# A change to a kernel

A Trainium2 kernel in Tile. Each change is traced through the code before it is run; then its result is given, and at the end why.

## The inputs

From the reference program:

~~~python
kernel_name = 'mk_adaln_d1_jaxref_r4_6d898b'
~~~

The reference program's inputs, by name, type and shape:

~~~text
L0_attn_x: float32 [2, 2048, 256]
L0_attn_qkv_w: float32 [768, 256]
L0_attn_qkv_b: float32 [768]
L0_attn_proj_w: float32 [256, 256]
L0_attn_proj_b: float32 [256]
L0_ffn_gate_w: float32 [8, 256]
L0_ffn_gate_b: float32 [8]
L0_ffn_expert_bias: float32 [8]
L0_ffn_w1: float32 [8, 256, 1024]
L0_ffn_b1: float32 [8, 1024]
L0_ffn_w2: float32 [8, 1024, 256]
L0_ffn_b2: float32 [8, 256]
L0_c: float32 [2, 256]
L0_wmod: float32 [256, 1536]
~~~

## The kernel

This version passes the check below.

~~~python
from contextlib import ExitStack
import numpy as np
import concourse.bass as bass
import concourse.tile as tile
from concourse import mybir
from concourse.bass import ds, ts
from concourse.masks import make_identity
from concourse._compat import with_exitstack
F32 = mybir.dt.float32
F32R = mybir.dt.float32r
I32 = mybir.dt.int32
AF = mybir.ActivationFunctionType
ALU = mybir.AluOpType
AX = mybir.AxisListType
NOSYNC = mybir.DependencyInfo(mybir.DependencyClass.NoSync, mybir.DependencyReason.DATA)
PSUM = bass.MemoryType.PSUM
DRAM = bass.MemoryType.DRAM
P = 128
B, N, C = 2, 2048, 256
H, D = 16, 16
NC2 = C // P
QB = 512
NQB = N // QB
TB = QB // P
NKT = N // P
NG = 4
KD = D + 1
KS = 3 * D
E, FF = 8, 1024
NF = FF // P
NTOK = B * N
NTT = NTOK // P
NEARLY = NTOK - 2 * QB
SOME = NEARLY // P - E + 1
SOME_PAIRS = -(-(SOME - E) // 2)
PAIRS = -(-(NTT - SOME - E) // 2)
SINGLES = NTT + E - 1 - SOME - 2 * PAIRS
W1ROW = NC2 * FF + NF
W2ROW = NF * C + C
NOBODY = 2.0 * NTOK
EPS = 1e-5
SCALE = D**-0.5
LEAD = 20
@with_exitstack
def adaln_block_kernel(ctx: ExitStack, tc: tile.TileContext, d: dict, out: bass.AP):
    nc = tc.nc
    def dram(shape, name):
        return dpool.tile(shape, F32, tag=name, name=name)
    dpool = ctx.enter_context(tc.tile_pool(name="scratch", bufs=1, space=DRAM))
    kd = [dram([H, 2, D // 2, 2, N], f"kd{b}") for b in range(B)]
    qd = [dram([H, 2, D // 2, 2, N], f"qd{b}") for b in range(B)]
    vd = [dram([NG, P, NKT, 4 * KD], f"vd{b}") for b in range(B)]
    hx = [dram([n, 2 * C], f"hx{n}") for n in (NEARLY, NTOK)]
    perm = dram([E * NTOK, 1], "perm")
    const = ctx.enter_context(tc.tile_pool(name="const", bufs=1))
    def ctile(shape, name, dtype=F32, pool=const):
        return pool.tile(shape, dtype, tag=name, name=name)
    cT = ctile([P, NC2, B], "cT")
    nc.sync.dma_start(out=cT, in_=d["cT"])
    ident = ctile([P, P], "ident")
    make_identity(nc, ident)
    mhalf = ctile([P, TB], "mhalf")
    nc.gpsimd.memset(mhalf, -0.5)
    xsrc = d["x"].rearrange("(i t p) c -> i p t c", t=TB, p=P)
    mods = ctile([P, 2, NC2, B], "mods")
    sb_row = [ctile([P, C], f"sb{b}") for b in range(B)]
    cb_row = [ctile([P, C], f"cb{b}") for b in range(B)]
    gapb = [ctile([P, C], f"gapb{b}") for b in range(B)]
    gb0 = ctile([P, C], "gb0")
    gbd = ctile([P, C], "gbd")
    cum = ctile([P, E], "cum")
    nc.gpsimd.memset(cum, 0.0)
    gw = ctile([P, NC2, E], "gw")
    gbias = ctile([P, 2, E], "gbias")
    ebase = ctile([P, E], "ebase")
    tri = ctile([P, P], "tri")
    ones = ctile([P, P], "ones")
    nc.gpsimd.memset(ones, 1.0)
    tokid = ctile([P, NTT], "tokid")
    rev = ctile([P, E], "rev")
    ap_ = ctx.enter_context(tc.tile_pool(name="attn_w", bufs=1))
    wk1 = ctx.enter_context(tc.tile_pool(name="work1", bufs=1))
    wk2 = ctx.enter_context(tc.tile_pool(name="work2", bufs=2))
    wk3 = ctx.enter_context(tc.tile_pool(name="work3", bufs=3))
    wk4 = ctx.enter_context(tc.tile_pool(name="work4", bufs=4))
    ptp = ctx.enter_context(tc.tile_pool(name="pt", bufs=8))
    ps_s = ctx.enter_context(tc.tile_pool(name="ps_s", bufs=3, space=PSUM))
    ps_m = ctx.enter_context(tc.tile_pool(name="ps_m", bufs=3, space=PSUM))
    ps_av = ctx.enter_context(tc.tile_pool(name="ps_av", bufs=1, space=PSUM))
    ps_w = ctx.enter_context(tc.tile_pool(name="ps_w", bufs=1, space=PSUM))
    prep = ExitStack()
    pr1 = prep.enter_context(tc.tile_pool(name="prep1", bufs=1))
    pr2 = prep.enter_context(tc.tile_pool(name="prep2", bufs=2))
    pr4 = prep.enter_context(tc.tile_pool(name="prep4", bufs=4))
    def atile(shape, name, dtype=F32):
        return ap_.tile(shape, dtype, tag=name, name=name)
    start_turn = [0]
    starting = [True]
    def wtile(name, shape=(P, QB)):
        if starting[0]:
            start_turn[0] += 1
            pool, tag = ((ps_w, "w"), (ps_s, "s"), (ps_m, "m"))[start_turn[0] % 3]
        else:
            pool, tag = ps_w, "w"
        return pool.tile(list(shape), F32, tag=tag, name=name)
    av = ps_av.tile([P, QB], F32, tag="av", name="av")
    nc.vector.memset(av, 0.0)
    def ptile(shape, name):
        return pr1.tile(shape, F32, tag=name, name=name)
    wqk = ptile([P, NC2, 4, P], "wqk")
    bqk = ptile([P, 4], "bqk")
    wv = ptile([P, NC2, C], "wv")
    vtmp = ptile([P, NG, TB, 4, KD], "vtmp")
    pwg = [atile([P, NC2, C], f"pwg{b}") for b in range(B)]
    kst = [atile([P, 2, N], f"kst{i}", F32R) for i in range(2)]
    vst = [atile([P, NKT, 4, KD], f"vst{i}") for i in range(2)]
    qst = [atile([P, 2, 2, QB], f"qst{i}", F32R) for i in range(3)]
    nmx = atile([P, P], "nmx")
    for i in range(3):
        if i < 2:
            (nc.gpsimd if i else nc.vector).memset(kst[i].bitcast(F32), 1.0)
        nc.gpsimd.memset(qst[i].bitcast(F32), 0.0)
    nc.gpsimd.memset(vtmp[:, :, :, :, D:KD].rearrange("p g t j o -> p (g t) (j o)"), 1.0)
    nc.gpsimd.memset(nmx, 0.0)
    wcol = wk1.tile([P, NC2, 2 * C], F32, tag="T", name="wcol")
    wsrc = d["wmod"].rearrange("(k p) m -> p k m", p=P)
    nc.scalar.dma_start(out=wcol, in_=wsrc[:, :, 0 : 2 * C])
    xin, css = {}, {}
    def load_x(i, key):
        xin[key] = wk3.tile([P, TB, C], F32, tag="x", name="x")
        nc.sync.dma_start(out=xin[key], in_=xsrc[i])
    def load_cs(blk):
        css[blk] = pr2.tile([P, 2, QB], F32, tag="cs", name="cs")
        nc.sync.dma_start(out=css[blk], in_=d["cs"][:, :, ts(blk, QB)])
    load_x(0, ("x", 0))
    nc.scalar.dma_start(out=wqk, in_=d["wqk"])
    nc.scalar.dma_start(out=bqk, in_=d["bqk"])
    load_cs(0)
    load_x(1, ("x", 1))
    nc.scalar.dma_start(out=wv, in_=d["wv"])
    load_cs(1)
    load_x(2, ("x", 2))
    load_x(3, ("x", 3))
    sc = ctile([P, NC2, B], "sc")
    nc.scalar.activation(sc, cT, AF.Exp, scale=-1.0)
    nc.vector.tensor_scalar_add(sc, sc, 1.0)
    nc.vector.reciprocal(sc, sc)
    nc.vector.tensor_mul(sc, cT, sc)
    pm = wtile("pm", (P, 2, NC2, B))
    for i in range(2):
        for ch in range(NC2):
            for k in range(NC2):
                nc.tensor.matmul(
                    pm[:, i, ch, :], wcol[:, k, ds(i * C + ch * P, P)], sc[:, k, :],
                    start=(k == 0), stop=(k == NC2 - 1),
                )
    nc.vector.tensor_copy(mods[:, 0], pm[:, 0])
    nc.vector.tensor_scalar_add(mods[:, 1], pm[:, 1], 1.0)
    def mod_rows():
        wrow = wk1.tile([P, NC2, 4 * C], F32, tag="dd", name="wrow")
        nc.sync.dma_start(out=wrow, in_=wsrc[:, :, 2 * C :])
        pw = wk1.tile([P, NC2, C], F32, tag="ot", name="pw")
        nc.sync.dma_start(out=pw, in_=d["pw"])
        pb = ptile([P, C], "pb")
        nc.sync.dma_start(out=pb, in_=d["pb"].partition_broadcast(P))
        vbT = ptile([P, NC2], "vbT")
        nc.sync.dma_start(out=vbT, in_=d["vbT"])
        scb = wk1.tile([P, NC2, B, P], F32, tag="T", name="scb")
        nc.gpsimd.tensor_copy(scb, sc.unsqueeze(3).to_broadcast([P, NC2, B, P]))
        vbb = ptile([P, NC2, P], "vbb")
        nc.gpsimd.tensor_copy(vbb, vbT.unsqueeze(2).to_broadcast([P, NC2, P]))
        for dst, name in ((gw, "gw"), (tri, "tri"), (tokid, "tokid")):
            nc.sync.dma_start(out=dst, in_=d[name])
        for dst, name in ((ebase, "ebase"), (rev, "rev")):
            nc.sync.dma_start(out=dst, in_=d[name].partition_broadcast(P))
        nc.sync.dma_start(out=gbias[:, 0, :], in_=d["gate_b"].partition_broadcast(P))
        nc.sync.dma_start(out=gbias[:, 1, :], in_=d["expert_bias"].partition_broadcast(P))
        yield
        for b in range(B):
            for kind in range(4):
                pg = wtile("pg", (P, C))
                for k in range(NC2):
                    nc.tensor.matmul(
                        pg, scb[:, k, b, :], wrow[:, k, ts(kind, C)],
                        start=(k == 0), stop=(k == NC2 - 1),
                    )
                if kind in (0, 3):
                    g = ptile([P, C], "g") if kind == 0 else (gb0, gbd)[b]
                    sgn = ptile([P, C], "sgn")
                    mag = ptile([P, C], "mag")
                    nc.vector.tensor_copy(g, pg)
                    nc.vector.tensor_scalar(sgn, g, 0.0, 2.0, ALU.is_ge, ALU.mult)
                    nc.vector.tensor_scalar_add(sgn, sgn, -1.0)
                    nc.vector.tensor_scalar(mag, g, -1.0, None, ALU.mult)
                    nc.vector.tensor_tensor(mag, mag, g, ALU.max)
                    nc.vector.tensor_scalar(mag, mag, 0.25, None, ALU.max)
                    nc.vector.tensor_mul(g, sgn, mag)
                    if kind == 0:
                        nc.gpsimd.tensor_tensor(
                            pwg[b], pw, g.unsqueeze(1).to_broadcast([P, NC2, C]), ALU.mult
                        )
                        nc.gpsimd.tensor_tensor(gapb[b], pb, g, ALU.mult)
                        yield
                        pv = wtile("pv", (P, C))
                        for k in range(NC2):
                            nc.tensor.matmul(
                                pv, vbb[:, k, :], pwg[b][:, k, :],
                                start=(k == 0), stop=(k == NC2 - 1),
                            )
                        nc.vector.tensor_tensor(gapb[b], gapb[b], pv, ALU.add)
                elif kind == 1:
                    nc.vector.tensor_copy(sb_row[b], pg)
                else:
                    nc.vector.tensor_scalar_add(cb_row[b], pg, 1.0)
                yield
        nc.gpsimd.tensor_tensor(gbd, gbd, gb0, ALU.subtract)
        nobody = ptile([P, E * NTT], "sgn")
        nc.gpsimd.memset(nobody, NOBODY)
        nc.sync.dma_start(out=perm.rearrange("(p r) o -> p (r o)", p=P), in_=nobody)
    scattered = {}
    def scatter(key, **args):
        one = nc.gpsimd.indirect_dma_start(**args).ins
        for other in scattered.setdefault(key, []):
            tc.declare_no_dep(one, other, reason="different rows")
        scattered[key].append(one)
    def stats(src):
        st = wk2.tile([P, TB, 6], F32, tag="st", name="st")
        mv = wk2.tile([P, TB, 2], F32, tag="mv", name="mv")
        rstd = wk2.tile([P, TB], F32, tag="rstd", name="rstd")
        shift = wk2.tile([P, TB], F32, tag="shift", name="shift")
        for t in range(TB):
            nc.vector.bn_stats(st[:, t, :], src(t))
            nc.vector.bn_aggr(mv[:, t, :], st[:, t, :])
            yield
        nc.gpsimd.tensor_scalar(rstd, mv[:, :, 1], EPS, None, ALU.add)
        nc.gpsimd.tensor_tensor(rstd, rstd, mhalf, ALU.pow)
        nc.vector.scalar_tensor_tensor(
            shift, mv[:, :, 0], -1.0, rstd, ALU.mult, ALU.mult
        )
        yield
        return shift, rstd
    def hat(eng, dst, src, shift, rstd, t):
        if eng is nc.scalar:
            eng.activation(
                dst, src, AF.Identity, bias=shift[:, t : t + 1], scale=rstd[:, t : t + 1]
            )
        else:
            eng.tensor_scalar(
                dst, src, rstd[:, t : t + 1], shift[:, t : t + 1], ALU.mult, ALU.add
            )
    def layernorm1(b, key, h, engines):
        x = xin.pop(key)
        shift, rstd = yield from stats(lambda t: x[:, t, :])
        for t in range(TB):
            hat(engines[t], x[:, t, :], x[:, t, :], shift, rstd, t)
            if t % 2:
                yield
        yield
        for ch in range(NC2):
            p = wtile("ln_t")
            for t in range(TB):
                nc.tensor.transpose(p[:, ts(t, P)], x[:, t, ts(ch, P)], ident)
            nc.scalar.activation(
                h[:, ch, :], p, AF.Identity,
                bias=mods[:, 0, ch, b : b + 1], scale=mods[:, 1, ch, b : b + 1],
            )
            yield
    def rope(h, kind, blk, dst):
        cs = css[blk]
        parts = []
        for eo in range(2):
            p = wtile("qk")
            for k in range(NC2):
                nc.tensor.matmul(
                    p, wqk[:, k, 2 * kind + eo, :], h[:, k, :],
                    start=(k == 0), stop=(k == NC2 - 1),
                )
            t = pr2.tile([P, 2, QB], F32, tag=f"t{eo}", name="t")
            for trig in range(2):
                nc.vector.scalar_tensor_tensor(
                    t[:, trig, :], p, bqk[:, 2 * kind + eo : 2 * kind + eo + 1], cs[:, trig, :],
                    ALU.add, ALU.mult,
                )
            parts.append(t)
            yield
        r, o = parts
        nc.gpsimd.tensor_tensor(r[:, 0, :], r[:, 0, :], o[:, 1, :], ALU.subtract)
        nc.gpsimd.tensor_tensor(r[:, 1, :], r[:, 1, :], o[:, 0, :], ALU.add)
        yield
        hi = pr2.tile([P, 2, QB], F32R, tag="hi", name="hi")
        nc.scalar.copy(hi, r)
        yield
        nc.gpsimd.tensor_tensor(r, r, hi.bitcast(F32), ALU.subtract)
        for l, part in enumerate((hi.bitcast(F32), r)):
            nc.sync.dma_start(out=dst[:, l, :, :, ts(blk, QB)], in_=part)
            yield
    def values(b, h, blk):
        for half in range(2):
            p = wtile("v", (P, 2, C))
            for t in range(2):
                for k in range(NC2):
                    nc.tensor.matmul(
                        p[:, t, :], h[:, k, ts(2 * half + t, P)], wv[:, k, :],
                        start=(k == 0), stop=(k == NC2 - 1),
                    )
            for t in range(2):
                nc.scalar.copy(
                    vtmp[:, :, 2 * half + t, :, 0:D],
                    p[:, t, :].rearrange("p (g j d) -> p g j d", g=NG, j=4),
                )
            yield
        nc.sync.dma_start(
            out=vd[b][:, :, ts(blk, TB), :].rearrange("g p t c -> p g (t c)"),
            in_=vtmp.rearrange("p g t j d -> p g (t j d)"),
        )
        yield
    def load_k(b, g, cols=slice(0, N)):
        k = kst[(b * NG + g) % 2]
        for j in range(2):
            s = kd[b].rearrange("h l d e n -> h l (d e) n")[4 * g + j : 4 * g + 4 : 2, :, :, cols]
            for i, l in enumerate((0, 0, 1)):
                (nc.scalar if starting[0] and j else nc.sync).dma_start(
                    out=k[ds(64 * j + D * i, D), :, cols].bitcast(F32),
                    in_=s[:, l].rearrange("p e n -> e p n"),
                )
    def load_v(b, g):
        nc.sync.dma_start(
            out=vst[(b * NG + g) % 2].rearrange("p t j d -> p t (j d)"), in_=vd[b][g]
        )
    def load_q(u):
        b, g, qb = units[u]
        for j in range(2):
            s = qd[b].rearrange("h l d e n -> h l (d e) n")[
                4 * g + j : 4 * g + 4 : 2, :, :, ts(qb, QB)
            ]
            for i, l in enumerate((0, 1, 0)):
                (nc.scalar if starting[0] and j else nc.sync).dma_start(
                    out=qst[u % 3][ds(64 * j + D * i, D), j].bitcast(F32),
                    in_=s[:, l].rearrange("p e n -> e p n"),
                )
    units = [(b, g, qb) for b in range(B) for g in range(NG) for qb in range(NQB)]
    NU = len(units)
    mxs = {}
    before = []
    def queue(one):
        if before:
            tc.add_manual_dep(one.ins, before[0].name, NOSYNC, reason="order")
        before[:] = [one.ins]
    HEADS = [(0, 0), (0, 1), (1, 0), (1, 1)]
    def max_mm(u, s, c):
        q, k = qst[u % 3], kst[u // NQB % 2]
        kc, qt = s // 4, s % 4
        p, j = HEADS[c]
        pm = ps_m.tile([P, QB], F32, tag="m", name="pm")
        one = nc.tensor.matmul(
            pm, q[0 : P - 1, j, p, ts(qt, P)], k[0 : P - 1, p, ts(kc, QB)],
            start=True, stop=True,
        )
        queue(one)
        nc.vector.tensor_reduce(mxs[u][:, 2 * j + p, qt, kc : kc + 1], pm, AX.X, ALU.max)
    def gather_max(u):
        nc.vector.tensor_reduce(
            nmx[:, 0:16].unsqueeze(2), mxs.pop(u).rearrange("p c t k -> p (c t) k"),
            AX.X, ALU.max, negate=True,
        )
    def set_shift(u):
        p = wtile("mt", (P, P))
        nc.tensor.transpose(p, nmx, ident)
        nt = wk2.tile([16, P], F32R, tag="nt", name="nt")
        nc.vector.tensor_copy(nt, p[0:16, :])
        nc.sync.dma_start(
            out=qst[u % 3][P - 1 : P]
            .bitcast(F32)
            .rearrange("o j p (t n) -> o (j p t) n", n=P),
            in_=nt.bitcast(F32),
        )
    def score(u, i, c):
        q, k = qst[u % 3], kst[u // NQB % 2]
        p, j = HEADS[c]
        s = ps_s.tile([P, QB], F32, tag="s", name="s")
        one = nc.tensor.matmul(
            s, k[:, p, ts(i, P)], q[:, j, p, :], start=True, stop=True
        )
        queue(one)
        pt = ptp.tile([P, QB], F32, tag="pt", name="pt")
        nc.scalar.activation(pt, s, AF.Exp, scale=SCALE)
        return pt
    def weigh(u, i, pts):
        v = vst[u // NQB % 2]
        for c in (1, 2, 3, 0):
            one = nc.tensor.matmul(
                av[ds(c * 32, KD), :], v[:, i, c, :], pts[c],
                start=(i == 0), stop=(i == NKT - 1),
            )
            queue(one)
    atts = {}
    def normalize(u, ot):
        b, g, qb = units[u]
        if g == 0:
            atts[b, qb] = wk4.tile([P, TB, C], F32, tag="att", name="att")
        yield
        p = wtile("ot_t", (P, TB, P))
        for t in range(TB):
            nc.tensor.transpose(p[:, t, :], ot[:, ts(t, P)], ident)
        pv = p.rearrange("p t (j r) -> p t j r", j=4)
        rec = wk2.tile([P, TB, 4], F32, tag="rec", name="rec")
        nc.vector.reciprocal(rec, pv[:, :, :, D])
        nc.vector.tensor_tensor(
            atts[b, qb][:, :, ts(g, 4 * D)].rearrange("p t (j d) -> p t j d", j=4),
            pv[:, :, :, 0:D],
            rec.unsqueeze(3).to_broadcast([P, TB, 4, D]),
            ALU.mult,
        )
        yield
    def transposed(src, copy):
        T = wk1.tile([P, NC2, QB], F32, tag="T", name="T")
        for ch in range(NC2):
            p = wtile("T_t")
            for t in range(TB):
                nc.tensor.transpose(p[:, ts(t, P)], src(t)[:, ts(ch, P)], ident)
            copy(T[:, ch, :], p)
            yield
        return T
    def finish_block(b, qb, fast):
        i = b * NQB + qb
        small = nc.vector if fast else nc.gpsimd
        load_x(i, ("r", i))
        yield
        xg = xin.pop(("r", i))
        gp = gapb[b].unsqueeze(1).to_broadcast([P, TB, C])
        small.tensor_tensor(xg, xg, gp, ALU.add)
        att = atts.pop((b, qb))
        aT = yield from transposed(lambda t: att[:, t, :], nc.scalar.copy)
        dd = wk1.tile([P, TB, 2 * C], F32, tag="dd", name="dd")
        for half in range(2):
            p = wtile("po", (P, 2, C))
            for t in range(2):
                for k in range(NC2):
                    nc.tensor.matmul(
                        p[:, t, :], aT[:, k, ts(2 * half + t, P)], pwg[b][:, k, :],
                        start=(k == 0), stop=(k == NC2 - 1),
                    )
            nc.vector.tensor_tensor(
                dd[:, ts(half, 2), C:], p, xg[:, ts(half, 2), :], ALU.add
            )
            yield
        shift, rstd = yield from stats(lambda t: dd[:, t, C:])
        h2 = dd[:, :, 0:C]
        for t in range(TB):
            hat(small, h2[:, t, :], dd[:, t, C:], shift, rstd, t)
            if t % 2:
                yield
        small.tensor_tensor(h2, h2, cb_row[b].unsqueeze(1).to_broadcast([P, TB, C]), ALU.mult)
        yield
        small.tensor_tensor(h2, h2, sb_row[b].unsqueeze(1).to_broadcast([P, TB, C]), ALU.add)
        yield
        yield
        for rows in hx:
            if (i + 1) * QB <= rows.shape[0]:
                nc.sync.dma_start(
                    out=rows[ts(i, QB), :].rearrange("(t p) c -> p t c", p=P), in_=dd
                )
        hT = yield from transposed(lambda t: h2[:, t, :], nc.scalar.copy)
        shape = [P, TB, E]
        p = wtile("gate", shape)
        for t in range(TB):
            for k in range(NC2):
                nc.tensor.matmul(
                    p[:, t, :], hT[:, k, ts(t, P)], gw[:, k, :],
                    start=(k == 0), stop=(k == NC2 - 1),
                )
        lg = wk2.tile(shape, F32, tag="lg", name="lg")
        mask = wk2.tile(shape, F32, tag="mask", name="mask")
        best = wk2.tile([P, TB], F32, tag="best", name="best")
        bb = best.unsqueeze(2).to_broadcast(shape)
        for k in range(2):
            nc.vector.tensor_tensor(
                lg, lg if k else p, gbias[:, k, :].unsqueeze(1).to_broadcast(shape), ALU.add
            )
        nc.vector.tensor_reduce(best, lg, AX.X, ALU.max)
        nc.vector.tensor_tensor(lg, lg, bb, ALU.is_equal)
        nc.vector.tensor_tensor(lg, lg, rev.unsqueeze(1).to_broadcast(shape), ALU.mult)
        nc.vector.tensor_reduce(best, lg, AX.X, ALU.max)
        nc.vector.tensor_tensor(mask, lg, bb, ALU.is_equal)
        cm = wk2.tile(shape, F32, tag="cm", name="cm")
        small.tensor_copy(cm[:, 0, :], cum)
        for t in range(TB):
            small.tensor_tensor(
                cm[:, t + 1, :] if t + 1 < TB else cum, cm[:, t, :], mask[:, t, :], ALU.add
            )
        yield
        p = wtile("rank", shape)
        nc.tensor.matmul(
            p.rearrange("p t e -> p (t e)"), tri, mask.rearrange("p t e -> p (t e)"),
            start=True, stop=False,
        )
        nc.tensor.matmul(
            p.rearrange("p t e -> p (t e)"), ones, cm.rearrange("p t e -> p (t e)"),
            start=False, stop=True,
        )
        nc.vector.tensor_tensor(lg, p, ebase.unsqueeze(1).to_broadcast(shape), ALU.add)
        nc.vector.tensor_tensor(lg, lg, mask, ALU.mult)
        nc.vector.tensor_reduce(best, lg, AX.X, ALU.add)
        row = wk2.tile([P, TB], I32, tag="row", name="row")
        nc.vector.tensor_copy(row, best)
        yield
        for t in range(TB):
            scatter(
                "perm", out=perm[:, :],
                out_offset=bass.IndirectOffsetOnAxis(ap=row[:, t : t + 1], axis=0),
                in_=tokid[:, i * TB + t : i * TB + t + 1], in_offset=None,
            )
        yield
    moe = {}
    def open_moe():
        prep.close()
        for name, bufs in (("m1", 1), ("m2", 2), ("m3", 3), ("m5", 5)):
            moe[name] = ctx.enter_context(tc.tile_pool(name=name, bufs=bufs))
        for name, n in (("some", NTT), ("all", NTT), ("odd", NTT // 2), ("slot", NTT), ("enum", E)):
            moe[name] = mtile([P, n], name)
            nc.sync.dma_start(out=moe[name], in_=d[name].partition_broadcast(P))
        moe["upto"] = mtile([P, E, E], "upto")
        nc.sync.dma_start(out=moe["upto"], in_=d["upto"].partition_broadcast(P).rearrange("p (e f) -> p e f", e=E))
        moe["part"] = mtile([P, 1], "part")
        nc.sync.dma_start(out=moe["part"], in_=d["part"])
    def mtile(shape, name, dtype=F32):
        return moe["m1"].tile(shape, dtype, tag=name, name=name)
    def tables(pairs, singles, lim, rows):
        ng, ns = pairs + singles, 2 * pairs + singles
        tt, red = nc.vector.tensor_tensor, nc.vector.tensor_reduce
        enum = moe["enum"]
        def summed(shape, vec, by, op, name):
            big = mtile(shape, "big")
            tt(big, vec, by, op)
            r = mtile(shape[:2], name)
            red(r, big, AX.X, ALU.add)
            return r
        def over(vec, n):
            return vec.unsqueeze(2).to_broadcast([P, vec.shape[1], n])
        def under(vec, n):
            return vec.unsqueeze(1).to_broadcast([P, n, vec.shape[1]])
        p = wtile("cnt", (P, E))
        nc.tensor.matmul(p, ones, cum, start=True, stop=True)
        cnt = mtile([P, E], "cnt")
        nc.vector.tensor_copy(cnt, p)
        left = summed([P, E, NTT], over(cnt, NTT), under(moe[lim], E), ALU.is_gt, "left")
        taken = moe.get("taken")
        if taken is None:
            taken = moe["taken"] = mtile([P, E], "taken")
            nc.vector.memset(taken, 0.0)
        else:
            tt(left, left, taken, ALU.subtract)
        yield
        row, te = mtile([P, ns], "lrow"), mtile([P, ng], "te")
        iw = mtile([P, ng], f"iw{lim}", I32)
        for g, n, at, gat in ((2, pairs, 0, 0), (1, singles, 2 * pairs, pairs)):
            number = left
            if g == 2:
                number = summed(
                    [P, E, NTT // 2], over(left, NTT // 2), under(moe["odd"], E), ALU.is_gt, "half"
                )
            end = summed([P, E, E], under(number, E), moe["upto"], ALU.mult, "end")
            base, where = mtile([P, E], "base"), mtile([P, E], "where")
            tt(base, end, number, ALU.subtract)
            nc.vector.scalar_tensor_tensor(where, enum, float(NTT), taken, ALU.mult, ALU.add)
            nc.vector.scalar_tensor_tensor(where, base, -float(g), where, ALU.mult, ALU.add)
            slot = moe["slot"][:, 0:n]
            shape = [P, n, E]
            oh, ge = mtile(shape, "oh"), mtile(shape, "ge")
            tt(oh, over(slot, E), under(base, n), ALU.is_ge)
            tt(ge, over(slot, E), under(end, n), ALU.is_ge)
            tt(oh, oh, ge, ALU.subtract)
            s_where = summed(shape, oh, under(where, n), ALU.mult, "s_where")
            tiles = row[:, at : at + g * n].rearrange("p (n g) -> p n g", g=g)
            for h in range(g):
                nc.vector.scalar_tensor_tensor(
                    tiles[:, :, h], slot, float(g), s_where, ALU.mult, ALU.add
                )
                if h:
                    nc.vector.tensor_scalar(tiles[:, :, h], tiles[:, :, h], float(h), None, ALU.add)
            s_te = summed(shape, oh, under(enum, n), ALU.mult, "s_te")
            nc.vector.tensor_scalar(
                iw[:, gat : gat + n], s_te, float(P), moe["part"], ALU.mult, ALU.add
            )
            if g == 2 or lim == "some":
                for bound in (end, base):
                    nc.vector.tensor_scalar(bound, bound, float(n), None, ALU.min)
                tt(base, end, base, ALU.subtract)
                nc.vector.scalar_tensor_tensor(taken, base, float(g), taken, ALU.mult, ALU.add)
                nc.vector.scalar_tensor_tensor(left, base, -float(g), left, ALU.mult, ALU.add)
            yield
        tt(row, row, ident[:, 0:ns], ALU.mult)
        rowp = mtile([P, 1], "rowp")
        red(rowp, row, AX.X, ALU.add)
        irow = mtile([P, 1], "irow", I32)
        nc.vector.tensor_copy(irow, rowp)
        who = mtile([P, P], "who")
        read = nc.gpsimd.indirect_dma_start(
            out=who, out_offset=None, in_=perm.rearrange("(r p) o -> r (p o)", p=P),
            in_offset=bass.IndirectOffsetOnAxis(ap=irow, axis=0),
        ).ins
        p = wtile("who_p", (P, P))
        nc.tensor.transpose(p, who, ident)
        tok = mtile([P, ns], "tok")
        nc.vector.tensor_copy(tok, p[:, 0:ns])
        if lim == "all":
            empty = mtile([P, singles], "empty")
            red(empty, oh, AX.X, ALU.add)
            nc.vector.tensor_scalar(empty, empty, -NOBODY, NOBODY, ALU.mult, ALU.add)
            tt(tok[:, 2 * pairs :], tok[:, 2 * pairs :], empty, ALU.add)
        iin = mtile([P, ns], f"iin{lim}", I32)
        nc.vector.tensor_scalar(iin, tok, float(NTOK - 1), None, ALU.min)
        iout = mtile([P, ns], f"iout{lim}", I32)
        nc.vector.tensor_copy(iout, tok)
        in_b1 = mtile([P, ns], f"in_b1{lim}")
        nc.vector.tensor_scalar(in_b1, tok, float(N), None, ALU.is_ge)
        yield
        for i in range(ng):
            cols = range(2 * i, 2 * i + 2) if i < pairs else range(pairs + i, pairs + i + 1)
            groups.append((iw[:, i : i + 1], cols, iin, iout, in_b1, rows, read))
    outd = out.rearrange("b n c -> (b n) c")
    groups = []
    w1s, w2s, xs, xTs, hids = {}, {}, {}, {}, {}
    def fetch(s):
        iw, cols, iin, _, _, rows, read = groups[s]
        xs[s] = []
        for i in cols:
            xs[s].append(moe["m5"].tile([P, 2 * C], F32, tag="xr", name="xr"))
            last = nc.gpsimd.indirect_dma_start(
                out=xs[s][-1], out_offset=None, in_=rows[:, :],
                in_offset=bass.IndirectOffsetOnAxis(ap=iin[:, i : i + 1], axis=0),
            ).ins
        for ws, name, width, other in ((w1s, "ew1", W1ROW, read), (w2s, "ew2", W2ROW, last)):
            ws[s] = moe["m2"].tile([P, width], F32, tag=name, name=name)
            with tc.issue_after(last if s else other):
                nc.gpsimd.indirect_dma_start(
                    out=ws[s], out_offset=None, in_=d[name],
                    in_offset=bass.IndirectOffsetOnAxis(ap=iw, axis=0),
                )
    def turn(s):
        g = len(xs[s])
        p = ps_w.tile([P, NC2, g, P], F32, tag="w", name="xT_p")
        for h in range(g):
            for k in range(NC2):
                nc.tensor.transpose(p[:, k, h, :], xs[s][h][:, ts(k, P)], ident)
        xTs[s] = moe["m2"].tile([P, NC2, g * P], F32, tag="xT", name="xT")
        nc.vector.tensor_copy(xTs[s], p.rearrange("p k g n -> p k (g n)"))
    def up(s):
        g, w, xT = len(xs[s]), w1s.pop(s), xTs.pop(s)
        hids[s] = [
            moe["m3"].tile([P, NF // 2, g * P], F32, tag="hid", name="hid") for _ in range(2)
        ]
        per = QB // (g * P)
        for f0 in range(0, NF, per):
            p = ps_m.tile([P, per, g * P], F32, tag="m", name="ph")
            for i in range(per):
                for k in range(NC2):
                    nc.tensor.matmul(
                        p[:, i, :], w[:, ds(k * FF + (f0 + i) * P, P)], xT[:, k, :],
                        start=(k == 0), stop=(k == NC2 - 1),
                    )
            for i in range(per):
                f = f0 + i
                hid = hids[s][f // 4][:, f % 4, :]
                bias = w[:, NC2 * FF + f : NC2 * FF + f + 1]
                if f0 // per % 2:
                    nc.vector.tensor_scalar(hid, p[:, i, :], bias, 0.0, ALU.add, ALU.max)
                else:
                    nc.scalar.activation(hid, p[:, i, :], AF.Relu, bias=bias)
    def down(s):
        _, cols, _, iout, in_b1, _, _ = groups[s]
        w, hid = w2s.pop(s), hids.pop(s)
        for h, (i, xr) in enumerate(zip(cols, xs.pop(s))):
            p = ps_s.tile([P, C], F32, tag="s", name="py")
            for f in range(NF):
                nc.tensor.matmul(
                    p, hid[f // 4][:, f % 4, ts(h, P)], w[:, ts(f, C)],
                    start=(f == 0), stop=(f == NF - 1),
                )
            gb = moe["m1"].tile([P, C], F32, tag="gb", name="gb")
            nc.vector.scalar_tensor_tensor(
                gb, gbd, in_b1[:, i : i + 1], gb0, ALU.mult, ALU.add
            )
            y = moe["m2"].tile([P, C], F32, tag="yo", name="yo")
            nc.vector.tensor_tensor(y, p, w[:, ds(NF * C, C)], ALU.add)
            nc.vector.tensor_tensor(y, y, gb, ALU.mult)
            nc.vector.tensor_tensor(y, y, xr[:, C:], ALU.add)
            scatter(
                "out", out=outd,
                out_offset=bass.IndirectOffsetOnAxis(ap=iout[:, i : i + 1], axis=0),
                in_=y, in_offset=None, bounds_check=NTOK - 1, oob_is_err=False,
            )
    def experts():
        fetch(0)
        fetch(1)
        yield
        turn(0)
        yield
        up(0)
        s = 0
        while s < len(groups):
            yield
            if s + 1 < len(groups):
                turn(s + 1)
            if s + 2 < len(groups):
                fetch(s + 2)
            yield
            if s + 1 < len(groups):
                up(s + 1)
            yield
            down(s)
            s += 1
    def run(gen):
        for _ in gen:
            pass
    def skewed(gens, by):
        live, turn = [], 0
        gens = list(gens)
        while gens or live:
            if gens and turn % by == 0:
                live.append(gens.pop(0))
            turn += 1
            live = [g for g in live if next(g, run) is not run]
    h0 = [pr4.tile([P, NC2, QB], F32, tag="h", name="h0") for _ in range(NQB)]
    def first(blk):
        yield from layernorm1(0, ("x", blk), h0[blk], (nc.scalar,) * TB)
        yield from rope(h0[blk], 1, blk, kd[0])
        if blk == 0:
            yield from rope(h0[0], 0, 0, qd[0])
            load_q(0)
        if blk + 2 < NQB:
            load_cs(blk + 2)
        load_k(0, 0, slice(blk * QB, (blk + 1) * QB))
    skewed([first(blk) for blk in range(NQB)], 6)
    for blk in range(NQB):
        run(values(0, h0[blk], blk))
    load_v(0, 0)
    load_cs(1)
    run(rope(h0[1], 0, 1, qd[0]))
    load_q(1)
    def rest_of_first():
        for blk in range(2, NQB):
            load_cs(blk)
            yield
            yield from rope(h0[blk], 0, blk, qd[0])
            if blk == 2:
                load_q(blk)
        yield from mod_rows()
    def second(blk):
        i = NQB + blk
        load_x(i, ("x", i))
        load_cs(blk)
        yield
        yield
        h = pr4.tile([P, NC2, QB], F32, tag="h", name="h")
        yield from layernorm1(1, ("x", i), h, (nc.gpsimd,) * TB)
        yield from rope(h, 1, blk, kd[1])
        yield from rope(h, 0, blk, qd[1])
        yield from values(1, h, blk)
    todo = [rest_of_first()] + [second(blk) for blk in range(NQB)]
    urgent, later = [], []
    def advance(queue, k=1):
        while queue and k:
            if next(queue[0], run) is run:
                queue.pop(0)
            else:
                k -= 1
    def first_experts():
        yield from tables(SOME_PAIRS, SOME - 2 * SOME_PAIRS, "some", hx[0])
        later.append(experts())
        advance(later)
    starting[0] = False
    last = None
    for T in range(-LEAD, NU * NKT):
        u, i = divmod(T, NKT)
        mu, ms = divmod(T + LEAD, NKT)
        if mu < NU and ms == 0:
            mxs[mu] = wk2.tile([P, 4, TB, 4], F32, tag="mx", name="mx")
        if T >= 0 and i == 1:
            if 3 <= u + 2 < NU:
                load_q(u + 2)
            if u % NQB == 0 and u + NQB < NU:
                load_k(*units[u + NQB][:2])
        if T >= 0 and i == 2 and u % NQB == 0 and u + NQB < NU:
            load_v(*units[u + NQB][:2])
        if ms == 0 and 0 < mu <= NU:
            set_shift(mu - 1)
        pts = []
        for c in range(4):
            if T >= 0:
                pts.append(score(u, i, c))
            if mu < NU:
                max_mm(mu, ms, c)
        if mu < NU and ms == NKT - 1:
            gather_max(mu)
        if last is not None:
            weigh(*last)
            lu, li, _ = last
            if li == NKT - 1:
                ot = wk1.tile([P, QB], F32, tag="ot", name="ot")
                nc.scalar.copy(ot, av)
                urgent.append(normalize(lu, ot))
                b, g, qb = units[lu]
                if g == NG - 1:
                    urgent.append(finish_block(b, qb, u == NU - 1))
                    if (b * NQB + qb + 1) * QB == NEARLY:
                        urgent.append(first_experts())
        last = (u, i, pts) if T >= 0 else None
        advance(urgent, 2)
        advance(todo)
        if not todo and not moe:
            open_moe()
    weigh(*last)
    ot = wk1.tile([P, QB], F32, tag="ot", name="ot")
    nc.scalar.copy(ot, av)
    urgent.append(normalize(NU - 1, ot))
    urgent.append(finish_block(B - 1, NQB - 1, True))
    urgent.append(tables(PAIRS, SINGLES, "all", hx[1]))
    while urgent:
        advance(urgent, 2)
        advance(later)
    while later:
        advance(later)
def _rope_tables():
    pos = np.arange(N, dtype=np.float32)
    inv = np.float32(1.0) / np.float32(10000.0) ** (
        np.arange(0, D, 2, dtype=np.float32) / np.float32(D)
    )
    freqs = (pos[None, :] * inv.astype(np.float32)[:, None]).astype(np.float32)
    cs = np.stack([np.cos(freqs), np.sin(freqs)], axis=1)
    return np.tile(cs, (H, 1, 1))
def kernel(**inputs):
    import concourse.bacc as _bacc
    import concourse.tile as _tile
    from concourse.bass_utils import run_bass_kernel_spmd as _run
    a = {k.removeprefix("L0_"): np.asarray(v) for k, v in inputs.items()}
    wqk, bqk = [], []
    for i in range(2):
        w = a["attn_qkv_w"][i * C : (i + 1) * C].reshape(H, D, C)
        bias = a["attn_qkv_b"][i * C : (i + 1) * C].reshape(H, D)
        for eo in range(2):
            wqk.append(w[:, eo::2].reshape(P, C))
            bqk.append(bias[:, eo::2].reshape(P))
    wqk = np.stack(wqk).transpose(2, 0, 1).reshape(NC2, P, 4, P).transpose(1, 0, 2, 3)
    def chunked(w):
        return w.reshape(NC2, P, -1).transpose(1, 0, 2)
    ew1 = np.concatenate(
        [
            a["ffn_w1"].reshape(E, NC2, P, FF).transpose(0, 2, 1, 3).reshape(E, P, NC2 * FF),
            a["ffn_b1"].reshape(E, NF, P).transpose(0, 2, 1),
        ],
        axis=2,
    ).reshape(E * P, W1ROW)
    ew2 = np.concatenate(
        [
            a["ffn_w2"].reshape(E, NF, P, C).transpose(0, 2, 1, 3).reshape(E, P, NF * C),
            np.broadcast_to(a["ffn_b2"][:, None, :], (E, P, C)),
        ],
        axis=2,
    ).reshape(E * P, W2ROW)
    f32 = np.float32
    arrays = {
        "x": a["attn_x"].reshape(NTOK, C),
        "wqk": wqk,
        "bqk": np.stack(bqk, axis=1),
        "wv": chunked(a["attn_qkv_w"][2 * C :].T),
        "vbT": a["attn_qkv_b"][2 * C :].reshape(NC2, P).T,
        "pw": chunked(a["attn_proj_w"].T),
        "pb": a["attn_proj_b"],
        "cs": _rope_tables(),
        "cT": a["c"].T.reshape(NC2, P, B).transpose(1, 0, 2),
        "wmod": a["wmod"],
        "gw": chunked(a["ffn_gate_w"].T),
        "gate_b": a["ffn_gate_b"],
        "expert_bias": a["ffn_expert_bias"],
        "ew1": ew1,
        "ew2": ew2,
        "tri": np.triu(np.ones((P, P), f32), 1),
        "tokid": np.arange(NTOK, dtype=f32).reshape(NTT, P).T,
        "ebase": np.arange(E, dtype=f32) * NTOK,
        "rev": E - np.arange(E, dtype=f32),
        "enum": np.arange(E, dtype=f32),
        "slot": np.arange(NTT, dtype=f32),
        "all": np.arange(NTT, dtype=f32) * P,
        "some": np.arange(NTT, dtype=f32) * P + P - 1,
        "odd": np.arange(NTT // 2, dtype=f32) * 2 + 1,
        "upto": np.tril(np.ones((E, E), f32)).reshape(E * E),
        "part": np.arange(P, dtype=f32).reshape(P, 1),
    }
    nc = _bacc.Bacc("TRN2", target_bir_lowering=False, num_devices=1)
    sent, d = {}, {}
    for name, v in arrays.items():
        sent[f"in_{name}"] = v = np.ascontiguousarray(v)
        d[name] = nc.dram_tensor(
            f"in_{name}", v.shape, mybir.dt.from_np(v.dtype), kind="ExternalInput"
        ).ap()
    out = nc.dram_tensor("out_x", (B, N, C), F32, kind="ExternalOutput").ap()
    with _tile.TileContext(nc, schedule_with_timeline_sim=True) as tc:
        adaln_block_kernel(tc, d, out)
    r = _run(nc, [sent], core_ids=[0])
    return r.results[0]["out_x"]
~~~

## The check

Each version is built for the chip and then run in the instruction-level simulator with its race detector on. The run must end, and the outputs must be finite and agree with the reference within bounds. A version can fail by a data race, a semaphore race, a deadlock, NaN or inf, wrong values, a read of memory that it has not written, or a refusal by the build. The simulator fills memory that was never written with NaN and refuses most reads of bytes that still belong to an earlier tile. Tile gives a tile its slot at its first write; tiles of one tag take their slots in the order in which the code first writes them, while other ready work may be reordered; a deadlock over slots is found when the kernel is built.

## Change 1, to the kernel above

~~~diff
--- before.py
+++ after.py
@@ -91,7 +91,6 @@
     prep = ExitStack()
     pr1 = prep.enter_context(tc.tile_pool(name="prep1", bufs=1))
     pr2 = prep.enter_context(tc.tile_pool(name="prep2", bufs=2))
-    pr4 = prep.enter_context(tc.tile_pool(name="prep4", bufs=4))
     def atile(shape, name, dtype=F32):
         return ap_.tile(shape, dtype, tag=name, name=name)
     start_turn = [0]
@@ -105,11 +104,11 @@
         return pool.tile(list(shape), F32, tag=tag, name=name)
     av = ps_av.tile([P, QB], F32, tag="av", name="av")
     nc.vector.memset(av, 0.0)
-    def ptile(shape, name):
-        return pr1.tile(shape, F32, tag=name, name=name)
-    wqk = ptile([P, NC2, 4, P], "wqk")
+    def ptile(shape, name, dtype=F32):
+        return pr1.tile(shape, dtype, tag=name, name=name)
+    wqk = ptile([P, 2, NC2, 4, P], "wqk", F32R)
     bqk = ptile([P, 4], "bqk")
-    wv = ptile([P, NC2, C], "wv")
+    wv = ptile([P, 2, NC2, C], "wv", F32R)
     vtmp = ptile([P, NG, TB, 4, KD], "vtmp")
     pwg = [atile([P, NC2, C], f"pwg{b}") for b in range(B)]
     kst = [atile([P, 2, N], f"kst{i}", F32R) for i in range(2)]
@@ -133,14 +132,20 @@
         css[blk] = pr2.tile([P, 2, QB], F32, tag="cs", name="cs")
         nc.sync.dma_start(out=css[blk], in_=d["cs"][:, :, ts(blk, QB)])
     load_x(0, ("x", 0))
-    nc.scalar.dma_start(out=wqk, in_=d["wqk"])
+    wqk32 = pr2.tile([P, NC2, 4, P], F32, tag="t0", name="wqk32")
+    nc.scalar.dma_start(out=wqk32, in_=d["wqk"])
     nc.scalar.dma_start(out=bqk, in_=d["bqk"])
     load_cs(0)
     load_x(1, ("x", 1))
-    nc.scalar.dma_start(out=wv, in_=d["wv"])
+    wv32 = pr2.tile([P, NC2, C], F32, tag="t1", name="wv32")
+    nc.scalar.dma_start(out=wv32, in_=d["wv"])
     load_cs(1)
     load_x(2, ("x", 2))
-    load_x(3, ("x", 3))
+    def split(dst, src, eng):
+        nc.scalar.copy(dst[:, 0], src)
+        eng.tensor_tensor(dst[:, 1], src, dst[:, 0].bitcast(F32), ALU.subtract)
+    split(wqk, wqk32, nc.vector)
+    split(wv, wv32, nc.vector)
     sc = ctile([P, NC2, B], "sc")
     nc.scalar.activation(sc, cT, AF.Exp, scale=-1.0)
     nc.vector.tensor_scalar_add(sc, sc, 1.0)
@@ -161,13 +166,14 @@
         nc.sync.dma_start(out=wrow, in_=wsrc[:, :, 2 * C :])
         pw = wk1.tile([P, NC2, C], F32, tag="ot", name="pw")
         nc.sync.dma_start(out=pw, in_=d["pw"])
-        pb = ptile([P, C], "pb")
+        tmp = pr2.tile([P, 6, C], F32, tag="h", name="tmp")
+        pb = tmp[:, 3, :]
         nc.sync.dma_start(out=pb, in_=d["pb"].partition_broadcast(P))
         vbT = ptile([P, NC2], "vbT")
         nc.sync.dma_start(out=vbT, in_=d["vbT"])
         scb = wk1.tile([P, NC2, B, P], F32, tag="T", name="scb")
         nc.gpsimd.tensor_copy(scb, sc.unsqueeze(3).to_broadcast([P, NC2, B, P]))
-        vbb = ptile([P, NC2, P], "vbb")
+        vbb = tmp[:, 4, :].rearrange("p (k n) -> p k n", k=NC2)
         nc.gpsimd.tensor_copy(vbb, vbT.unsqueeze(2).to_broadcast([P, NC2, P]))
         for dst, name in ((gw, "gw"), (tri, "tri"), (tokid, "tokid")):
             nc.sync.dma_start(out=dst, in_=d[name])
@@ -185,9 +191,9 @@
                         start=(k == 0), stop=(k == NC2 - 1),
                     )
                 if kind in (0, 3):
-                    g = ptile([P, C], "g") if kind == 0 else (gb0, gbd)[b]
-                    sgn = ptile([P, C], "sgn")
-                    mag = ptile([P, C], "mag")
+                    g = tmp[:, 0, :] if kind == 0 else (gb0, gbd)[b]
+                    sgn = tmp[:, 1, :]
+                    mag = tmp[:, 2, :]
                     nc.vector.tensor_copy(g, pg)
                     nc.vector.tensor_scalar(sgn, g, 0.0, 2.0, ALU.is_ge, ALU.mult)
                     nc.vector.tensor_scalar_add(sgn, sgn, -1.0)
@@ -214,7 +220,7 @@
                     nc.vector.tensor_scalar_add(cb_row[b], pg, 1.0)
                 yield
         nc.gpsimd.tensor_tensor(gbd, gbd, gb0, ALU.subtract)
-        nobody = ptile([P, E * NTT], "sgn")
+        nobody = tmp[:, 5, :]
         nc.gpsimd.memset(nobody, NOBODY)
         nc.sync.dma_start(out=perm.rearrange("(p r) o -> p (r o)", p=P), in_=nobody)
     scattered = {}
@@ -256,24 +262,32 @@
             if t % 2:
                 yield
         yield
+        turned = []
         for ch in range(NC2):
             p = wtile("ln_t")
             for t in range(TB):
                 nc.tensor.transpose(p[:, ts(t, P)], x[:, t, ts(ch, P)], ident)
+            turned.append(p)
+            yield
+        h32 = x.rearrange("p t c -> p (t c)").rearrange("p (k n) -> p k n", k=NC2)
+        for ch, p in enumerate(turned):
             nc.scalar.activation(
-                h[:, ch, :], p, AF.Identity,
+                h32[:, ch, :], p, AF.Identity,
                 bias=mods[:, 0, ch, b : b + 1], scale=mods[:, 1, ch, b : b + 1],
             )
-            yield
+        yield
+        split(h, h32, engines[0] if b else nc.vector)
+        yield
+    PRODUCTS = [(l, m, k) for l, m in ((0, 0), (1, 0), (0, 1)) for k in range(NC2)]
     def rope(h, kind, blk, dst):
         cs = css[blk]
         parts = []
         for eo in range(2):
             p = wtile("qk")
-            for k in range(NC2):
+            for n, (l, m, k) in enumerate(PRODUCTS):
                 nc.tensor.matmul(
-                    p, wqk[:, k, 2 * kind + eo, :], h[:, k, :],
-                    start=(k == 0), stop=(k == NC2 - 1),
+                    p, wqk[:, l, k, 2 * kind + eo, :], h[:, m, k, :],
+                    start=(n == 0), stop=(n == len(PRODUCTS) - 1),
                 )
             t = pr2.tile([P, 2, QB], F32, tag=f"t{eo}", name="t")
             for trig in range(2):
@@ -298,10 +312,10 @@
         for half in range(2):
             p = wtile("v", (P, 2, C))
             for t in range(2):
-                for k in range(NC2):
+                for n, (l, m, k) in enumerate(PRODUCTS):
                     nc.tensor.matmul(
-                        p[:, t, :], h[:, k, ts(2 * half + t, P)], wv[:, k, :],
-                        start=(k == 0), stop=(k == NC2 - 1),
+                        p[:, t, :], h[:, m, k, ts(2 * half + t, P)], wv[:, l, k, :],
+                        start=(n == 0), stop=(n == len(PRODUCTS) - 1),
                     )
             for t in range(2):
                 nc.scalar.copy(
@@ -721,26 +735,26 @@
                 live.append(gens.pop(0))
             turn += 1
             live = [g for g in live if next(g, run) is not run]
-    h0 = [pr4.tile([P, NC2, QB], F32, tag="h", name="h0") for _ in range(NQB)]
+    h0 = {}
+    def split_h():
+        return pr2.tile([P, 2, NC2, QB], F32R, tag="h", name="h")
     def first(blk):
+        h0[blk] = split_h()
         yield from layernorm1(0, ("x", blk), h0[blk], (nc.scalar,) * TB)
+        if blk == 0:
+            load_x(3, ("x", 3))
         yield from rope(h0[blk], 1, blk, kd[0])
-        if blk == 0:
-            yield from rope(h0[0], 0, 0, qd[0])
-            load_q(0)
+        load_k(0, 0, slice(blk * QB, (blk + 1) * QB))
+        if blk < 2:
+            yield from rope(h0[blk], 0, blk, qd[0])
+            load_q(blk)
         if blk + 2 < NQB:
             load_cs(blk + 2)
-        load_k(0, 0, slice(blk * QB, (blk + 1) * QB))
-    skewed([first(blk) for blk in range(NQB)], 6)
-    for blk in range(NQB):
-        run(values(0, h0[blk], blk))
+        yield from values(0, h0[blk], blk)
+    skewed([first(blk) for blk in range(NQB)], 8)
     load_v(0, 0)
-    load_cs(1)
-    run(rope(h0[1], 0, 1, qd[0]))
-    load_q(1)
     def rest_of_first():
         for blk in range(2, NQB):
-            load_cs(blk)
             yield
             yield from rope(h0[blk], 0, blk, qd[0])
             if blk == 2:
@@ -752,7 +766,7 @@
         load_cs(blk)
         yield
         yield
-        h = pr4.tile([P, NC2, QB], F32, tag="h", name="h")
+        h = split_h()
         yield from layernorm1(1, ("x", i), h, (nc.gpsimd,) * TB)
         yield from rope(h, 1, blk, kd[1])
         yield from rope(h, 0, blk, qd[1])
~~~

### Trace

1. The hunks in order:
- Pool `pr4` goes, and `ptile` takes a dtype.
- `wqk` becomes [P,2,2,4,128] F32R and `wv` becomes [P,2,2,256] F32R. They are filled from `wqk32` (tag `t0`) and `wv32` (tag `t1`) by `split`.
- `load_x(3)` moves.
- `mod_rows` takes `pb`, `vbb`, `g`, `sgn`, `mag` and `nobody` from one `tmp` tile, tag `h` of `pr2`.
- `layernorm1` collects both transposed PSUM tiles in `turned`, then writes `h32`, a view of `x`, then splits into `h`.
- `rope` and `values` run six products each.
- `h` has two slots of [P,2,2,512]. `first` is reordered, `skewed` goes from 6 to 8, and the `load_cs(1)` after `skewed` and the `load_cs(blk)` in `rest_of_first` go.

2. Space per partition. The old `h` took 4 x 4096 B and the new one takes 2 x 8192 B, which is equal. `wqk` adds 4096 B and `wv` adds 2048 B. The separate `pb`, `vbb`, `g`, `sgn` and `mag` free 5 x 1024 B. Net growth is 1024 B, so no sum is formed. `wqk32` is 4096 B, equal to a `t0` tile; `wv32` is 2048 B, under a `t1` tile.

3. Does `split` have legal operands and written sources? `nc.scalar.copy(dst[:, 0], src)` writes the high half in F32R. The second op reads it through `bitcast(F32)` and writes `dst[:, 1]`. All are SBUF, so VectorE and GpSimd may both run it. For `wqk`, `src` comes from the DMA into `wqk32`. Both halves exist before the matmuls of `rope`. Legal.

4. Are the products right? `PRODUCTS` is (0,0),(1,0),(0,1), each for k=0,1. That is high x high, low weight x high h, and high weight x low h: six matmuls with start at n=0 and stop at n=5. In `values` the two t groups share a bank but run one after the other on disjoint columns. The Trainium skill's PSUM page says a first matmul clears bits, not data, so the finished t=0 columns survive.

5. Does the two-slot `h` hold in the start phase? Yields of `first`: stats 5, hats 2, one more, transposes 2, activations 1, split 1, so `layernorm1` gives 12. `rope` gives 6, the second `rope` 6, `values` 3. `first(0)` reads `h0[0]` last in its call 26, turn 25. `first(2)` starts at turn 16 and splits in its call 12, turn 27. `first(3)` starts at turn 24 and splits at turn 35; `first(1)` makes its last read at turn 33. Each earlier tile has all its readers traced before its slot is asked for.

6. Are `cs` and `x` loaded in time? `load_cs(2)` comes in call 25 of `first(0)`, turn 24, after both ropes of block 0; `first(2)` needs it at turn 28. `load_cs(3)` comes at turn 32 and is needed at turn 36. `css[2]` and `css[3]` then stay for `rest_of_first`, because `load_cs(0)` of `second(0)` follows it in `todo`. `load_x(3)` comes in call 13 of `first(0)`, after the last access of x0, and is used from turn 24.

7. Is `tmp` sound? Rows 0 to 5 have 256 columns each; `nobody` needs E*NTT = 256. `pb` is written by DMA and `vbb` by `tensor_copy` before reading. Its slot request follows the last reads of `h0[2]` and `h0[3]` in `rest_of_first`, and its own readers end before `second(0)` writes its `h`. This closes.

8. `layernorm1` in the start phase. `p = wtile("ln_t")` is called twice before either is read. With `starting[0]` true the tag rotates over `w`, `s` and `m`, so two successive calls within one generator normally get different tags. Even with other generators between them, the same tag `w` for both would need a multiple of three calls apart. For block 0, at turns 8 and 9, `first(1)` is only in its stats, which call no `wtile`; the two tiles have different tags. The activation for ch=0 can follow both transposes.

9. For blocks 1 to 3 the neighbours matter. `first(1)` transposes in its calls 9 and 10, turns 16 and 17. `first(0)` is at calls 17 and 18, the DMA steps of `rope`, without `wtile`. `first(2)` transposes at turns 24 and 25; `first(0)` allocates one `v` tile at each of those turns, `first(1)` is in DMA steps. Generators run oldest first, so the two `ln_t` tiles are two calls apart and differ in tag. `first(3)` transposes at turns 32 and 33 with `first(1)` likewise allocating `v`, again two calls apart. The start phase gets through.

10. Does it still hold in `second`? `starting[0] = False` stands before the main loop, and `second(blk)` runs only from `advance(todo)` inside it. There `wtile` returns `pool, tag = ps_w, "w"`, and `ps_w` has `bufs=1`. So turned[0] and turned[1] want the same single slot.

11. The chain for b=1, first trip:
- ch=0: four transposes write turned[0], which takes the slot.
- ch=1: four transposes want to write turned[1]. They need turned[0] released, hence its last reader finished.
- That reader is `nc.scalar.activation(h32[:, 0, :], p, ...)`, traced after the ch=1 transposes.
- `h32[:, 0, :]` is flat elements 0 to 511 of `x`, i.e. t=0 and t=1, all 256 columns. The ch=1 transposes read `x[:, t, 128:256]`, which lies in those elements for t=0 and t=1.
- So the activation has a write-after-read dependency on the ch=1 transposes.

12. Can reordering open the ring? The transposes wait for the slot, the slot for the activation, the activation for the transposes. All three edges are data or slot edges, so priority does not matter. The old loop read each `p` before the next was made and wrote to `h` rather than `x`, so neither edge existed. PSUM is 3+3+1+1 = 8 banks, and `ps_w` has one buffer as printed.

13. Weighing: the start phase, operands, products and `h` slots close. The ring in `second(0)` is met on every schedule while the slots are assigned at build, before any value exists. The forecast is a deadlock over the single `w` slot.

Verdict before the run: it deadlocks (chance of passing: 4 in 100).

### Result

The version deadlocked.

~~~text
DeadlockException: Deadlock detected!
Tile x_4536 (needed by I-4537, InstDMACopy from kernel.py::130) is waiting for a slot of tag 'x' (without tag= or offset=, a tile's tag is its name) of pool 'work3' (bufs=3); all of that tag's slots are held by x_1250, x_2349, x_3431.
Tile cs_3433 (needed by I-3434, InstDMACopy from kernel.py::133) is waiting for a slot of tag 'cs' (without tag= or offset=, a tile's tag is its name) of pool 'prep2' (bufs=2); all of that tag's slots are held by cs_1252, cs_2351.
Tile ot_t_1641 (needed by I-1642, InstMatmult from kernel.py::418) is waiting for a slot of tag 'w' of pool 'ps_w' (bufs=1); all of that tag's slots are held by ln_t_1601.
If the tiles on a line above must be live at the same time, raise bufs= for their tag or give some of them another tag.
  line 912, in kernel: with _tile.TileContext(nc, schedule_with_timeline_sim=True) as tc:
~~~

## Why change 1 failed

Another version passed the same check. Against the failing version:

~~~diff
--- before.py
+++ after.py
@@ -262,20 +262,16 @@
             if t % 2:
                 yield
         yield
-        turned = []
+        h32 = pr2.tile([P, NC2, QB], F32, tag="t0", name="h32")
         for ch in range(NC2):
             p = wtile("ln_t")
             for t in range(TB):
                 nc.tensor.transpose(p[:, ts(t, P)], x[:, t, ts(ch, P)], ident)
-            turned.append(p)
-            yield
-        h32 = x.rearrange("p t c -> p (t c)").rearrange("p (k n) -> p k n", k=NC2)
-        for ch, p in enumerate(turned):
             nc.scalar.activation(
                 h32[:, ch, :], p, AF.Identity,
                 bias=mods[:, 0, ch, b : b + 1], scale=mods[:, 1, ch, b : b + 1],
             )
-        yield
+            yield
         split(h, h32, engines[0] if b else nc.vector)
         yield
     PRODUCTS = [(l, m, k) for l, m in ((0, 0), (1, 0), (0, 1)) for k in range(NC2)]
~~~

The message shows `ot_t_1641` waiting for the one slot of tag `w`, held by `ln_t_1601`. That tile is likely `turned[0]` of `second(0)`, whose `x` and `cs` are likely `x_1250` and `cs_1252`.

After the ch=0 transposes the generator yields, so `normalize` asks for `w` next, and `turned[1]` comes behind it. The slot frees only after the ch=0 activation. That activation writes `h32[:, 0, :]`, a view of `x` covering t=0 and t=1 with all 256 columns. The ch=1 transposes, traced earlier, still read `x[:, t, ts(ch, P)]`, columns 128 to 255 of those same t. So the activation waits for transposes that wait for `w` behind `ot_t`, and the ring closes. The stalls on `x` and `cs` are likely its consequences: `second(0)` never finishes with its tiles, and later blocks queue up.

Tile's rules on slots and first-write order, with `ps_w` at `bufs=1`, decide the case. The message confirms the holder.

The repair gives `h32` its own tile of tag `t0`, which removes the dependency on the ch=1 transposes. It also puts the activation inside the loop before `yield`, so the reader is traced before the next `w` tile. This is a cure.

On a chip. The build stops while the instructions are being ordered, so no program exists and nothing reaches a chip.

The trace in hindsight. The forecast was right. Steps 10 and 11 decided it: the single `w` slot, and `h32[:, 0, :]` overlapping what the ch=1 transposes read. They leave out that `ot_t_1641` queues between the two `ln_t` tiles; the ring is the same.

Step 12 is false in "neither edge existed". In the old loop the second `ln_t` of `second(0)` also needed the slot that the ch=0 activation frees; the activation's write-after-read dependency on the ch=1 transposes was absent, so there was no cycle.

The counts of steps 2, 5, 6, 8 and 9 hold on recount, among them 12 yields in `layernorm1`, splits at turns 27 and 35, and 1024 B net growth. The later pass of the repaired version, which keeps the `h` slots, `tmp` and `PRODUCTS`, supports steps 3, 4 and 7.

To carry over. When a change delays the read of a tile in a one-slot tag until after the next tile of that tag is written, check whether the delayed reader overwrites anything the writers of that next tile still read. Check it for the phase in which the tag really has one slot, and count the other users of the tag that run at each `yield`.
